# A sequence model of attention, GELU MLP and recurrent scan layers

A Trainium2 kernel in Tile, and a series of changes to it. Each change is traced through the code, then its result is given.

The kernel runs several layers one after another over a batch of eight, keeping the activations between layers in DRAM tiles. The operands of many products are split into a high and a low F32R part, and `mm3` sums each term as three matmuls into one PSUM tile. In `attention` one Python loop over `n` interleaves the work of batch pairs that lie 16 steps apart: PE writes the tiles of pool `pg`, and ScalarE and VectorE read them through closures that `posts = todo` hands to the next step. Softmax runs on VectorE, ScalarE and Pool, `flip` transposes the probabilities, and `pv` and `outproj` finish a pair. Tile's slot releases and tracked tile dependencies order the engines.

## The inputs

The reference program's inputs, by name, type and shape:

~~~text
x: float32 [8, 256, 512]
ctx_2048: float32 [8, 256, 512]
mask_1x1xSxS2_fc1: float32 [1, 1, 256, 256]
mask_Bx1xSxS2_ff1: float32 [8, 1, 256, 256]
L0_xattn_w_q: float32 [512, 512]
L0_xattn_w_k: float32 [512, 512]
L0_xattn_w_v: float32 [512, 512]
L0_xattn_w_o: float32 [512, 512]
L0_xattn_alpha: float32 []
L1_xattn_Wqkv0: float32 [3072, 256]
L1_xattn_Wqkv1: float32 [3072, 256]
L1_xattn_Winj0: float32 [3072, 256]
L1_xattn_Winj1: float32 [3072, 256]
L1_xattn_Wo: float32 [256, 1024]
L1_xattn_bo: float32 [256]
L1_xattn_r_w_bias: float32 [16, 64]
L2_xattn_ln1_s: float32 [512]
L2_xattn_ln1_b: float32 [512]
L2_xattn_w_qkv: float32 [512, 1536]
L2_xattn_b_qkv: float32 [1536]
L2_xattn_w_ao: float32 [512, 512]
L2_xattn_b_ao: float32 [512]
L2_xattn_ln2_s: float32 [512]
L2_xattn_ln2_b: float32 [512]
L2_xattn_w_q: float32 [512, 512]
L2_xattn_b_q: float32 [512]
L2_xattn_w_kv: float32 [512, 1024]
L2_xattn_b_kv: float32 [1024]
L2_xattn_w_co: float32 [512, 512]
L2_xattn_b_co: float32 [512]
L2_xattn_ln3_s: float32 [512]
L2_xattn_ln3_b: float32 [512]
L2_xattn_w1: float32 [512, 2048]
L2_xattn_b1: float32 [2048]
L2_xattn_w2: float32 [2048, 512]
L2_xattn_b2: float32 [512]
L3_xattn_ln1_w: float32 [512]
L3_xattn_ln1_b: float32 [512]
L3_xattn_ln2_w: float32 [512]
L3_xattn_ln2_b: float32 [512]
L3_xattn_maa_x: float32 [512]
L3_xattn_maa_w1: float32 [512, 160]
L3_xattn_maa_w2: float32 [5, 32, 512]
L3_xattn_maa_stack: float32 [1, 5, 512]
L3_xattn_time_decay: float32 [512]
L3_xattn_td_w1: float32 [512, 64]
L3_xattn_td_w2: float32 [64, 512]
L3_xattn_u: float32 [32, 16, 1]
L3_xattn_Wr: float32 [512, 512]
L3_xattn_Wk: float32 [512, 512]
L3_xattn_Wv: float32 [512, 512]
L3_xattn_Wg: float32 [512, 512]
L3_xattn_Wo: float32 [512, 512]
L3_xattn_gn_w: float32 [512]
L3_xattn_gn_b: float32 [512]
L3_xattn_ffn_maa_k: float32 [512]
L3_xattn_ffn_maa_r: float32 [512]
L3_xattn_Wfk: float32 [512, 512]
L3_xattn_Wfr: float32 [512, 512]
L3_xattn_Wfv: float32 [512, 512]
~~~

## The kernel

This version passes the check below. Parts that the changes do not touch are left out, as marked.

~~~python
import math
from contextlib import ExitStack
from itertools import chain
import numpy as _np
import concourse.bass as bass
import concourse.tile as tile
from concourse import mybir
from concourse._compat import with_exitstack
from concourse.masks import make_identity
F32 = mybir.dt.float32
F32R = mybir.dt.float32r
AF = mybir.ActivationFunctionType
ALU = mybir.AluOpType
AX = mybir.AxisListType
PSUM = bass.MemoryType.PSUM
DRAM = bass.MemoryType.DRAM
P = 128
SH = 256
H = 512
class K:
    def __init__(self, tc):
        self.tc = tc
        self.nc = tc.nc
        self.mark = {}
    def hi(self, eng, dst, src):
        nc = self.nc
        if eng == "a":
            nc.scalar.copy(dst, src)
        elif eng == "v":
            nc.vector.tensor_copy(dst, src)
        else:
            nc.gpsimd.tensor_scalar(dst, src, 1.0, 1.0, ALU.mult, ALU.mult)
    def lo(self, eng, dst, src, hi):
        nc = self.nc
        e = nc.vector if eng == "v" else nc.gpsimd
        e.tensor_tensor(dst, src, hi.bitcast(F32), ALU.subtract)
    def split(self, hi, lo, src, e1="a", e2="v"):
        self.hi(e1, hi, src)
        self.lo(e2, lo, src, hi)
    def mm3(self, ps, terms):
        n = len(terms)
        for i, (lh, ll, rh, rl) in enumerate(terms):
            self.nc.tensor.matmul(ps, lh, rh, start=(i == 0), stop=False)
            self.nc.tensor.matmul(ps, lh, rl, start=False, stop=False)
            self.nc.tensor.matmul(ps, ll, rh, start=False, stop=(i == n - 1))
def layer0(k, B, ident, xn, xT, cT, wq, wk, wv, woT, alpha, zout):
    tc, nc = k.tc, k.nc
    scale = 1.0 / math.sqrt(H)
    with ExitStack() as ctx:
        wp = ctx.enter_context(tc.tile_pool(name="l0w", bufs=1, reuse_waits="tile"))
        al = wp.tile([P, 1], F32, name="al0")
        nc.sync.dma_start(al, alpha.broadcast_to((P, 1)))
        MTh = wp.tile([P, 4, H], F32R, name="MTh"); MTl = wp.tile([P, 4, H], F32R, name="MTl")
        WVh = wp.tile([P, 4, H], F32R, name="WVh"); WVl = wp.tile([P, 4, H], F32R, name="WVl")
        gp = ctx.enter_context(tc.tile_pool(name="l0g", bufs=3, space=PSUM, reuse_waits="tile"))
        with tc.tile_pool(name="l0s", bufs=2, reuse_waits="tile") as sp:
            for (a, b, dh, dl) in ((wk, wq, MTh, MTl), (wv, woT, WVh, WVl)):
                hl = []
                for nm, src in (("a", a), ("b", b)):
                    f = sp.tile([P, 4, H], F32, tag="wf", name="wf")
                    nc.sync.dma_start(f, src.rearrange("(c p) h -> p c h", p=P))
                    h_ = sp.tile([P, 4, H], F32R, tag="wh" + nm, name="wh")
                    l_ = sp.tile([P, 4, H], F32R, tag="wl" + nm, name="wl")
# ... lines 64 to 67 left out
                for m in range(4):
                    ps = gp.tile([P, H], F32, tag="g", name="g")
                    k.mm3(ps, [(ah[:, c, m * P:m * P + P], alo[:, c, m * P:m * P + P], bh[:, c], bl[:, c]) for c in range(4)])
                    k.split(dh[:, m], dl[:, m], ps)
        ip = ctx.enter_context(tc.tile_pool(name="l0i", bufs=2, reuse_waits="tile"))
        sp = ctx.enter_context(tc.tile_pool(name="l0t", bufs=2, reuse_waits="tile"))
        s2 = ctx.enter_context(tc.tile_pool(name="l0sm", bufs=3, reuse_waits="tile"))
        pp = ctx.enter_context(tc.tile_pool(name="l0p", bufs=2, space=PSUM, reuse_waits="tile"))
        for bp in range(B // 2):
            b0 = 2 * bp
            xc = {}
            for nm, src in (("c", cT), ("x", xT)):
                f = ip.tile([P, 4, 2, SH], F32, tag="inf", name="inf")
                for c in range(4):
                    nc.sync.dma_start(f[:, c], src[b0:b0 + 2, c * P:c * P + P].rearrange("b p s -> p b s"))
                h_ = ip.tile([P, 4, 2, SH], F32R, tag=nm + "h", name="inh")
                l_ = ip.tile([P, 4, 2, SH], F32R, tag=nm + "l", name="inl")
# ... lines 85 to 89 left out
            tTh = sp.tile([P, 4, 2, SH], F32R, name="tTh"); tTl = sp.tile([P, 4, 2, SH], F32R, name="tTl")
            for m in range(4):
                ps = gp.tile([P, 2, SH], F32, tag="g", name="g")
                k.mm3(ps, [(MTh[:, c, m * P:m * P + P], MTl[:, c, m * P:m * P + P], ch[:, c], cl[:, c]) for c in range(4)])
                k.split(tTh[:, m], tTl[:, m], ps)
            for bb in range(2):
                b = b0 + bb
                uh = sp.tile([P, 2, H], F32R, name="uh"); ul = sp.tile([P, 2, H], F32R, name="ul")
                for st in range(2):
                    ps = gp.tile([P, H], F32, tag="g", name="g")
# ... lines 100 to 102 left out
                S = pp.tile([P, 2, SH], F32, tag="S", name="S")
# ... lines 104 to 106 left out
                mx = s2.tile([P, 2], F32, name="mx")
                nc.vector.tensor_reduce(mx, S, AX.X, ALU.max)
                nb = s2.tile([P, 2], F32, name="nb")
                nc.vector.tensor_scalar(nb, mx, -scale, None, ALU.mult)
                sm = s2.tile([P, 2], F32, name="sm")
                Pm = s2.tile([P, 2, SH], F32, name="Pm")
                for it in range(2):
                    nc.scalar.activation(Pm[:, it], S[:, it], AF.Exp, bias=nb[:, it:it + 1], scale=scale, accum_out=sm[:, it:it + 1])
                r = s2.tile([P, 2], F32, name="r")
                nc.vector.reciprocal(r, sm)
                ra = s2.tile([P, 2], F32, name="ra")
                nc.vector.tensor_scalar(ra, r, al, None, ALU.mult)
                T = pp.tile([P, 2, SH], F32, tag="T", name="T")
# ... lines 120 to 122 left out
                Th = s2.tile([P, 2, SH], F32R, name="Th"); Tl = s2.tile([P, 2, SH], F32R, name="Tl")
                k.split(Th, Tl, T)
                xr = s2.tile([P, 2, H], F32, name="xr")
                nc.sync.dma_start(xr, xn[b].rearrange("(t p) h -> p t h", p=P))
                z = s2.tile([P, 2, H], F32, name="z")
                for it in range(2):
                    ps = gp.tile([P, H], F32, tag="g", name="g")
# ... lines 130 to 133 left out
def layer1(k, B, ident, z, u, w, woT, bo, rwb, zout):
    tc, nc = k.tc, k.nc
    NP = 8
    NU = (B // 2) * NP
    ET = mybir.EngineType
    with ExitStack() as ctx:
        E = ctx.enter_context
        pool = lambda **a: E(tc.tile_pool(reuse_waits="tile", **a))
# ... lines 142 to 144 left out
        X2s = [cp.tile([P, 2, 2, 512], F32R, name=f"X2_{i}") for i in range(2)]
        K2s = [cp.tile([P, 2, 2, 512], F32R, name=f"K2_{i}") for i in range(2)]
        with tc.tile_pool(name="l1zz", bufs=1, reuse_waits="tile") as zzp:
            zz = zzp.tile([64, 512], F32, name="zz")
# ... lines 149 to 160 left out
        bot = op.tile([P, 2], F32, name="bot", bufs=1); nc.sync.dma_start(bot, bo)
        rb = op.tile([P, NP], F32, name="rb", bufs=1); nc.sync.dma_start(rb, rwb)
        ones = op.tile([P, P], F32, name="ones", bufs=1)
        nc.vector.memset(ones, 1.0)
        mean = op.tile([P, P], F32, name="mean", bufs=1)
        nc.vector.memset(mean, 1.0 / SH)
        sm = pool(name="l1s", bufs=2)
        dp = E(tc.tile_pool(name="l1d", bufs=2, space=DRAM))
# ... lines 169 to 173 left out
        def raw(bp, q):
            d = A.setdefault(bp, {})
            src, c = (z, u)[q // 2], q % 2
            f = d["f", q] = zp.tile([P, 2, 512], F32, tag="f", name="f", bufs=2)
            nc.sync.dma_start(f, src[2 * bp:2 * bp + 2, c * P:c * P + P].rearrange("b p l -> p b l"))
        def acts(bp, q):
            d = A[bp]
            f, c = d["f", q], q % 2
            h_ = zp.tile([P, 2, 512], F32R, tag=f"{q}h", name="zh")
            l_ = zp.tile([P, 2, 512], F32R, tag=f"{q}l", name="zl")
            k.split(h_, l_, f, "a", "v" if q % 2 or bp == 0 else "p")
            d[q] = h_, l_
            if q == 0:
                d["acc"] = ap_.tile([P, 2, 2, 512], F32, tag="acc", name="acc")
            if q < 2:
                nc.scalar.activation(d["acc"][:, c], f, AF.Identity, bias=bot[:, c:c + 1])
        def load_w(un, t):
            wf = U.setdefault(un, {})["wf", t] = wp.tile([P, 2, 2, 2, P], F32, tag="wf", name="wf")
            nc.sync.dma_start(wf, w[un % NP, :, t])
        def weights(un, t, eng="pp"):
            wf = U[un]["wf", t]
            wh = wp.tile([P, 2, 2, 2, P], F32R, tag="wh", name="wh", bufs=3)
            wl = wp.tile([P, 2, 2, 2, P], F32R, tag="wl", name="wl", bufs=3)
            for i in range(2):
                k.split(wh[:, i], wl[:, i], wf[:, i], *eng)
            U[un]["w", t] = wh, wl
        def gemm(un, t, i, part):
            d, a = U[un], A[un // NP]
            hs = slice(i * SH, i * SH + SH)
            if part == 0:
                d["g"] = pg.tile([P, 2, SH], F32, tag="g", name="g")
# ... lines 205 to 214 left out
            if i == 0:
                if t == 0:
                    d["X1"], d["X2"] = xp.tile([P, 2, 2, 512], F32R, tag="X1", name="X1"), X2s[un % 2]
                elif t == 1:
                    d["K1"], d["K2"] = xp.tile([P, 2, 2, 512], F32R, tag="K1", name="K1"), K2s[un % 2]
                else:
                    d["VT"] = vp.tile([P, 2, 512], F32, tag="VT", name="VT", bufs=1)
# ... lines 222 to 243 left out
        def turn_v(un, bb):
            d = U[un]
            ps = (p_s if bb else pg).tile([P, 4, P], F32, tag="s" if bb else "g", name="vt")
            for j in range(4):
                nc.tensor.transpose(ps[:, j], d["VT"][:, bb, j * P:j * P + P], ident)
            v = d["V", bb] = vp.tile([P, 4, P], F32, tag="V", name="V")
            posts.append((lambda: nc.scalar.copy(v, ps), None))
        def row_max(un, m):
            d = U[un]
            bb, h, it = m // 2 % 2, m % 2, m // 4
            if m == 0:
                d["mc"] = sm.tile([P, 4, 4], F32, name="mc")
            ps = p_s.tile([P, 512], F32, tag="s", name="s")
            nc.tensor.matmul(ps, d["X1"][:, bb, h, it * P:it * P + P], d["K1"][:, bb, h], start=True, stop=True)
            nc.vector.tensor_reduce(d["mc"][:, it, 2 * bb + h:2 * bb + h + 1], ps, AX.X, ALU.max)
        def max_rows(un):
            d = U[un]
            pm = p_s.tile([4, 512], F32, tag="s", name="pm")
            for it in range(4):
                nc.tensor.transpose(pm[:, it * P:it * P + P], d["mc"][:, it], ident)
            for bb in range(2):
                for h in range(2):
                    nc.scalar.copy(d["X2"][64:68, bb, h], pm)
        def probs(un, s):
# ... lines 268 to 270 left out
            if h == 0:
                d["P", s // 2] = ppl.tile([P, 2, 512], F32, tag="P", name="Pt")
            ps = p_t.tile([P, 512], F32, tag="t", name="t")
# ... lines 274 to 278 left out
        def pv(un, g):
            d = U[un]
            bb, j = divmod(g, 4)
            if j == 0:
                d["pav"] = p_a.tile([P, 512], F32, tag="av", name="pav")
            pav, Pt = d["pav"], d["P", g]
            for h in range(2):
                nc.tensor.matmul(pav[h * 64:h * 64 + 64], d["V", bb][:, j, h * 64:h * 64 + 64], Pt[:, h], start=(j == 0), stop=(j == 3))
            if j == 1:
                d["Q", bb] = ppl.tile([P, 2, 512], F32, tag="Q", name="Q", bufs=2)
                ins = nc.vector.tensor_tensor(d["Q", bb], d["P", g - 1], Pt, ALU.add)
                if un == NU - 1 and bb == 1:
                    k.mark["v"] = getattr(ins, "ins", ins)
            elif j > 1:
                nc.vector.tensor_tensor(d["Q", bb], d["Q", bb], Pt, ALU.add)
            if j == 3:
                av = d["av", bb] = ap_.tile([P, 512], F32, tag="av", name="av", bufs=3)
                posts.append((lambda: nc.scalar.copy(av, pav), None))
        def load_wo(un):
            U[un]["wof"] = op.tile([P, SH], F32, tag="wof", name="wof", bufs=1)
            nc.sync.dma_start(U[un]["wof"], woT[:, un % NP])
        def wo_split(un):
            wo = U[un]["wo"] = [op.tile([P, SH], F32R, tag=n, name=n) for n in ("woh", "wol")]
            k.split(*wo, U[un]["wof"], "p", "p")
        def sums(un):
            d = U[un]
            ps = p_s.tile([P, 512], F32, tag="s", name="psum")
            for i in range(4):
                nc.tensor.matmul(ps[32 * i:32 * i + 32], ones[:, :32], d["Q", i // 2][:, i % 2], start=True, stop=True, tile_position=(0, 32 * i))
            def spread():
                ss = ap_.tile([P, 512], F32, tag="av", name="ss", bufs=3)
                nc.scalar.copy(ss, ps)
                d1 = dp.tile([4, 512], F32, tag="d1", name="d1")
                for i in range(4):
                    nc.sync.dma_start(d1[i:i + 1], ss[32 * i:32 * i + 1])
                rr = sm.tile([P, 16], F32, tag="rr", name="rr")
# ... lines 315 to 317 left out
        def sums2(un):
            d = U[un]
            r2 = sm.tile([P, 16], F32, tag="r2", name="r2")
            nc.vector.reciprocal(r2, d["rr"])
            d2 = dp.tile([4, 512], F32, tag="d2", name="d2")
            nc.sync.dma_start(d2.rearrange("r (q c) -> (r q) c", c=16), r2)
            for bb in range(2):
                r_ = d["r", bb] = ap_.tile([P, 512], F32, tag="rb", name="rb_")
                for h in range(2):
                    nc.sync.dma_start(r_[64 * h:64 * h + 64], d2[2 * bb + h:2 * bb + h + 1].broadcast_to((64, 512)))
        def sums_now(un, bb):
            d = U[un]
            ps = p_s.tile([P, 8], F32, tag="s", name="sc")
# ... lines 331 to 333 left out
            r = sm.tile([P, 8], F32, tag="r2", name="r2")
            nc.vector.reciprocal(r, ps)
            D = ppl.tile([P, 2, 512], F32, tag="P", name="D")
# ... lines 337 to 340 left out
        def sums_now2(un, bb):
            d = U[un]
            D = d["D", bb]
            pr = d["r", bb] = p_s.tile([P, 512], F32, tag="s", name="pr")
            for h in range(2):
                nc.tensor.matmul(pr[64 * h:64 * h + 64], ones[:, :64], D[:, h], start=True, stop=True)
        def heads(un, bb, eng="ap"):
            d = U[un]
            an = d["av", bb]
            nc.vector.tensor_tensor(an, an, d["r", bb], ALU.mult)
            d["a", bb] = [ap_.tile([P, 512], F32R, tag=n, name=n, bufs=1) for n in ("ah", "al")]
            k.split(*d["a", bb], an, *eng)
        def outproj(un, bb, ot):
            d = U[un]
            acc = A[un // NP]["acc"]
            po = pg.tile([P, 512], F32, tag="g", name="po")
            os_ = slice(ot * P, ot * P + P)
            k.mm3(po, [(d["wo"][0][:, os_], d["wo"][1][:, os_], *d["a", bb])])
            posts.append((lambda: nc.vector.tensor_tensor(acc[:, ot, bb], acc[:, ot, bb], po, ALU.add), None))
        def centre(bp, bb):
            d = A[bp]
            acc = d["acc"]
            ps = p_s.tile([P, 512], F32, tag="s", name="mu")
            for ot in range(2):
                nc.tensor.matmul(ps, mean, acc[:, ot, bb], start=(ot == 0), stop=(ot == 1))
            s = d["sq", bb] = ppl.tile([P, 2, 512], F32, tag="P", name="sq")
            def post():
                for ot in range(2):
                    x = acc[:, ot, bb]
                    ins = nc.vector.tensor_tensor(x, x, ps, ALU.subtract)
                    if bb == ot == 0:
                        k.mark["v2"] = getattr(ins, "ins", ins)
                    nc.scalar.activation(s[:, ot], x, AF.Square)
            posts.append((None, post))
        def variance(bp, bb):
            d = A[bp]
            ps = p_s.tile([P, 4], F32, tag="s", name="va")
# ... lines 378 to 380 left out
            if bb == 0:
                d["va"] = sm.tile([P, 8], F32, tag="va", name="va", bufs=1)
            posts.append((None, lambda: nc.vector.tensor_copy(d["va"][:, 4 * bb:4 * bb + 4], ps)))
        def deviation(bp):
            va = A[bp]["va"]
            nc.scalar.activation(va, va, AF.Sqrt, bias=k.eps)
            nc.vector.reciprocal(va, va)
        def spread_dev(bp, bb):
            d = A[bp]
            D = d["D", bb] = ppl.tile([P, 2, 4, P], F32, tag="P", name="D")[:, 0]
            for it in range(4):
                nc.vector.tensor_scalar(D[:, it], ident, d["va"][:, 4 * bb + it:4 * bb + it + 1], None, ALU.mult)
        def normed(bp, bb):
            d = A[bp]
            ps = p_s.tile([P, 4, P], F32, tag="s", name="rs")
            nc.tensor.matmul(ps, ones, d["D", bb], start=True, stop=True)
            def post():
                for ot in range(2):
                    x = d["acc"][:, ot, bb]
                    nc.vector.tensor_tensor(x, x, ps.rearrange("p q c -> p (q c)"), ALU.mult)
                nc.sync.dma_start(zout[2 * bp + bb].rearrange("(t p) l -> p t l", p=P), d["acc"][:, :, bb])
# ... lines 402 to 528 left out
def ln_rows(k, pool, dst, src, n):
    nc = k.nc
    mv = pool.tile([P, n, 2], F32, tag="mv", name="mv")
    for i in range(n):
        st = pool.tile([P, 6], F32, tag="st", name="st")
        nc.vector.bn_stats(st, src[i])
        nc.vector.bn_aggr(mv[:, i], st)
    sd = pool.tile([P, n], F32, tag="sd", name="sd")
    nc.scalar.activation(sd, mv[:, :, 1], AF.Sqrt, bias=k.eps)
    rd = pool.tile([P, n], F32, tag="rd", name="rd")
# ... lines 539 to 541 left out
def attention(k, B, ident, xin, xout, wq, wk, wv, wo, bq, bk, bv, bo, lns, lnb, mask, kvT):
    tc, nc = k.tc, k.nc
    HD = 32
    scale = 1.0 / math.sqrt(HD)
    self_kv = kvT is None
    NB = B // 2
    with ExitStack() as ctx:
        E = ctx.enter_context
        sp = E(tc.tile_pool(name="atp", bufs=4, reuse_waits="tile"))
        ip = E(tc.tile_pool(name="ati", bufs=1, reuse_waits="tile"))
        sm = E(tc.tile_pool(name="atm", bufs=4, reuse_waits="tile"))
        cp = E(tc.tile_pool(name="atc", bufs=1, reuse_waits="tile"))
        hl = E(tc.tile_pool(name="ath", bufs=1, reuse_waits="tile"))
        cp2 = E(tc.tile_pool(name="atd", bufs=1, reuse_waits="tile"))
        qp = E(tc.tile_pool(name="atq", bufs=2, reuse_waits="tile"))
        xp = E(tc.tile_pool(name="atx", bufs=2, reuse_waits="tile"))
        pg = E(tc.tile_pool(name="atg", bufs=2, space=PSUM, reuse_waits="tile"))
        p_s = E(tc.tile_pool(name="ats", bufs=2, space=PSUM, reuse_waits="tile"))
        p_a = E(tc.tile_pool(name="ata", bufs=1, space=PSUM, reuse_waits="tile"))
        S, masks = {}, {}
        def load_in(bp):
            d = S[bp] = {}
            xi = d["xi"] = ip.tile([P, 4, H], F32, tag="xi", name="xi")
            for bb in range(2):
                nc.sync.dma_start(xi[:, 2 * bb:2 * bb + 2], xin[2 * bp + bb].rearrange("(t p) e -> p t e", p=P))
        def get_mask(b):
            key = b if mask.shape[0] > 1 else 0
            if key not in masks:
                n = 2 if mask.shape[0] > 1 else 1
                m = xp.tile([P, 2, SH], F32, tag="mk", name="mk", bufs=n)
                nc.sync.dma_start(m, mask[key].rearrange("(t p) j -> p t j", p=P))
                c = xp.tile([P, 2, SH], F32, tag="mc", name="mc", bufs=n)
# ... lines 574 to 577 left out
        def row(nm, a):
            t = ip.tile([P, H], F32, name=nm)
            nc.sync.dma_start(t, a.broadcast_to((P, H)))
            return t
        def col(nm, a):
            t = cp2.tile([P, 4], F32, name=nm)
            nc.sync.dma_start(t, a)
            return t
        s_, b_ = row("lns", lns), row("lnb", lnb)
        def pre(eng, ins):
            if eng in k.mark:
                tc.add_manual_dep(k.mark[eng], getattr(ins, "ins", ins).name, mybir.DependencyInfo(mybir.DependencyClass.NoSync, mybir.DependencyReason.DATA))
        def weight(name, src):
            h_, l_ = [(cp2 if name == "wv" else cp).tile([P, 4, H], F32R, name=name + e) for e in "hl"]
            s3 = src.rearrange("(c p) n -> p c n", p=P)
            for c0 in (0, 2):
                f = sp.tile([P, 2, H], F32, tag="T", name="wst")
# ... lines 595 to 601 left out
        W = {}
        def stats(bp, tks):
            d = S[bp]
            if "mv" not in d:
                d["mv"] = sm.tile([P, 4, 2], F32, tag="mv", name="mv", bufs=2)
            for tk in tks:
                st = sm.tile([P, 6], F32, tag="st", name="st")
# ... lines 609 to 611 left out
            if 3 in tks:
                d["sd"] = sm.tile([P, 4], F32, tag="sd", name="sd", bufs=2)
# ... lines 614 to 616 left out
        def norm(bp, tks):
            d = S[bp]
            if 0 in tks:
                d["rd"] = sm.tile([P, 4], F32, tag="rd", name="rd", bufs=2)
# ... lines 621 to 629 left out
        def turn(bp, tk):
            d = S[bp]
            if tk == 0:
                d["x"] = [hl.tile([P, 4, 512], F32R, tag=n, name=n) for n in ("xh", "xl")]
                if self_kv:
                    d["kv"] = d["x"]
            ps = pg.tile([P, 4, P], F32, tag="g", name="g")
            for c in range(4):
                nc.tensor.transpose(ps[:, c], d["xi"][:, tk, c * P:c * P + P], ident)
            sl = slice(tk * P, tk * P + P)
            h_, l_ = d["x"][0][:, :, sl], d["x"][1][:, :, sl]
            return lambda: k.hi("a", h_, ps), lambda: k.lo("v", l_, ps, h_)
        def load_kv(bp, c):
            d = S[bp]
            if c == 0:
                d["kv"] = [xp.tile([P, 4, 2, SH], F32R, tag=n, name=n, bufs=1).rearrange("p c b s -> p c (b s)") for n in ("kh", "kl")]
            f = xp.tile([P, 2, SH], F32, tag="kf", name="kf")
            nc.sync.dma_start(f, kvT[2 * bp:2 * bp + 2, c * P:c * P + P].rearrange("b p s -> p b s"))
            return None, lambda: k.split(d["kv"][0][:, c], d["kv"][1][:, c], f.rearrange("p b s -> p (b s)"), "p", "p")
        def qk(bp, t, nm):
            d = S[bp]
            xh, xl = d["x"] if nm == "q" else d["kv"]
            os_ = slice(t * P, t * P + P)
            ps = pg.tile([P, 2, SH], F32, tag="g", name="g")
            k.mm3(ps, [(W[nm][0][:, c, os_], W[nm][1][:, c, os_], xh[:, c], xl[:, c]) for c in range(4)])
            T = d[nm, t] = qp.tile([96, 2, 4, SH], F32R, tag=nm, name=nm)
            bias = q_ if nm == "q" else k_
            r0 = 64 if nm == "q" else 32
            def act():
                for h in range(4):
                    hs = slice(32 * h, 32 * h + 32)
                    nc.scalar.activation(T[0:32, :, h], ps[hs], AF.Identity, bias=bias[hs, t:t + 1])
            def rest():
                for h in range(4):
                    hs = slice(32 * h, 32 * h + 32)
                    nc.vector.scalar_tensor_tensor(T[r0:r0 + 32, :, h], ps[hs], bias[hs, t:t + 1], T[0:32, :, h].bitcast(F32), ALU.add, ALU.subtract)
                for bb in range(2):
                    k.hi("p", T[96 - r0:128 - r0, bb], T[0:32, bb].bitcast(F32))
            return act, rest
        def value(bp, tk):
            d = S[bp]
            sl = slice(tk * P, tk * P + P)
            ps = pg.tile([P, H], F32, tag="g", name="g")
            k.mm3(ps, [(d["kv"][0][:, c, sl], d["kv"][1][:, c, sl], W["v"][0][:, c], W["v"][1][:, c]) for c in range(4)])
            V = d["v", tk] = xp.tile([P, H], F32, tag="V", name="V", bufs=8)
            return lambda: nc.scalar.copy(V, ps), None
        def outproj(bp, tk):
            d = S[bp]
            b, r0 = 2 * bp + tk // 2, tk % 2 * P
            sl = slice(tk * P, tk * P + P)
            ps = pg.tile([P, H], F32, tag="g", name="g")
            for c in range(4):
                nc.tensor.matmul(ps, d["av", c][:, sl], W["o"][:, c], start=(c == 0), stop=(c == 3))
            xr = d["xr", tk]
            def post():
                nc.vector.tensor_tensor(xr, xr, ps, ALU.add)
                nc.scalar.dma_start(xout[b, r0:r0 + P], xr)
            return None, post
        def load_xr(bp, tk):
            b, r0 = 2 * bp + tk // 2, tk % 2 * P
            xr = S[bp]["xr", tk] = xp.tile([P, H], F32, tag="xr", name="xr")
            nc.sync.dma_start(xr, xin[b, r0:r0 + P])
            return None, lambda: nc.gpsimd.tensor_tensor(xr, xr, bot, ALU.add)
        def scores(u):
            bp, t, bb, hp = u
            d = S[bp]
            ps = d["S", u] = p_s.tile([P, 2, 2, SH], F32, tag="S", name="S")
            for h2 in range(2):
                for it in range(2):
                    h = 2 * hp + h2
                    nc.tensor.matmul(ps[:, h2, it], d["q", t][:, bb, h, it * P:it * P + P], d["k", t][:, bb, h], start=True, stop=True)
        def soft(u):
            bp, t, bb, hp = u
            d = S[bp]
            m, c = get_mask(2 * bp + bb)
            T = d["T", u] = sp.tile([P, 2, 2, SH], F32, tag="T", name="T")
            nc.vector.tensor_tensor(T, d["S", u], m.unsqueeze(1).broadcast_to((P, 2, 2, SH)), ALU.mult)
            mx = sm.tile([P, 4], F32, tag="mx", name="mx")
            for i in range(4):
                sl = T[:, i // 2, i % 2]
                nc.vector.tensor_tensor_reduce(sl, sl, c[:, i % 2], 1.0, -3.0e38, ALU.add, ALU.max, mx[:, i:i + 1])
            nb = sm.tile([P, 4], F32, tag="nb", name="nb")
            nc.vector.tensor_scalar(nb, mx, -scale, None, ALU.mult)
            sums = d["sums", u] = sm.tile([P, 4], F32, tag="sums", name="sums")
            for i in range(4):
                sl = T[:, i // 2, i % 2]
                nc.scalar.activation(sl, sl, AF.Exp, bias=nb[:, i:i + 1], scale=scale, accum_out=sums[:, i:i + 1])
        def scale_p(u):
            d = S[u[0]]
            r = sm.tile([P, 4], F32, tag="r", name="r")
            nc.vector.reciprocal(r, d["sums", u])
            for i in range(4):
                sl = d["T", u][:, i // 2, i % 2]
                nc.gpsimd.tensor_scalar(sl, sl, r[:, i:i + 1], 1.0, ALU.mult, ALU.mult)
        def flip(u, h2):
            d = S[u[0]]
            Tp = p_a.tile([P, 2, SH], F32, tag="T", name="Tp")
            for jt in range(2):
                for it in range(2):
                    nc.tensor.transpose(Tp[:, jt, it * P:it * P + P], d["T", u][:, h2, it, jt * P:jt * P + P], ident)
            PT = d["PT", u, h2] = xp.tile([P, 2, SH], F32, tag="PT", name="PT", bufs=6)
            nc.scalar.copy(PT, Tp)
        def pv(u):
            bp, t, bb, hp = u
            if hp == 0:
                return
            d = S[bp]
            if bb == 0:
                d["av", t] = xp.tile([P, 512], F32, tag="av", name="av", bufs=6)
            pa = p_a.tile([P, SH], F32, tag="av", name="pa")
            for jt in range(2):
                for h in range(4):
                    o = t * P + 32 * h
                    nc.tensor.matmul(pa[32 * h:32 * h + 32], d["v", 2 * bb + jt][:, o:o + 32], d["PT", (bp, t, bb, h // 2), h % 2][:, jt],
                                     start=(jt == 0), stop=(jt == 1), tile_position=(0, 32 * h))
            nc.scalar.activation(d["av", t][:, bb * SH:bb * SH + SH], pa, AF.Identity, bias=v_[:, t:t + 1])
        unit = lambda n: (n // 16, n % 16 // 4, n % 4 // 2, n % 2)
        NS = 16 * NB
        posts = []
        for n in range(-13, NS + 13):
            todo = []
# ... lines 751 to 764 left out
            for bp in range(NB):
# ... lines 766 to 773 left out
                if r in (-12, -11):
                    stats(bp, (0, 1) if r == -12 else (2, 3))
                if -10 <= r < -6:
                    norm(bp, (r + 10,))
                if r == -6 and bp == 0:
                    W["v"] = weight("wv", wv)
                    W["o"] = cp2.tile([P, 4, H], F32, name="wot")
                    nc.sync.dma_start(W["o"], wo.rearrange("(c p) n -> p c n", p=P))
                    bot = cp2.tile([P, H], F32, name="bot")
                    nc.sync.dma_start(bot, bo.broadcast_to((P, H)))
                if not self_kv and -8 <= r < -4:
                    todo.append(load_kv(bp, r + 8))
                if r == -6:
                    todo += [turn(bp, tk) for tk in range(4)]
                if -6 < r < 10 and r % 2:
                    todo.append(qk(bp, (r + 5) // 4, "kq"[r % 4 // 2]))
                if r in (-4, -2, 0, 2):
                    todo.append(value(bp, r // 2 + 2))
                o = (20, 21, 22, 23) if last else (20, 22, 24, 28)
                if r + 2 in o:
                    todo.append(load_xr(bp, o.index(r + 2)))
                if r in o:
                    todo.append(outproj(bp, o.index(r)))
            if 2 < n <= NS + 2:
                flip(unit(n - 3), 1)
            if 3 < n <= NS + 3:
                pv(unit(n - 4))
            posts = todo
        for _, f in posts:
            f()
def mlp(k, B, ident, xin, xout, w1, b1, w2, b2, lns, lnb):
    tc, nc = k.tc, k.nc
    NB = B // 2
    with ExitStack() as ctx:
        E = ctx.enter_context
        cp = E(tc.tile_pool(name="mlc", bufs=1, reuse_waits="tile"))
        st = E(tc.tile_pool(name="mlst", bufs=3, reuse_waits="tile"))
        xp = E(tc.tile_pool(name="mlx", bufs=1, reuse_waits="tile"))
        sm = E(tc.tile_pool(name="mlm", bufs=4, reuse_waits="tile"))
        hp = E(tc.tile_pool(name="mlh", bufs=3, reuse_waits="tile"))
        pg = E(tc.tile_pool(name="mlg", bufs=4, space=PSUM, reuse_waits="tile"))
        p_o = E(tc.tile_pool(name="mlo", bufs=1, space=PSUM, reuse_waits="tile"))
        rows = lambda x, bp: x[2 * bp:2 * bp + 2].rearrange("b (t p) e -> p (b t) e", p=P)
        X, W1, W2, q_ = {}, {}, {}, []
        def load(dst, src):
            if q_:
                with tc.issue_after(q_[-1]):
                    ins = nc.sync.dma_start(dst, src)
            else:
                ins = nc.sync.dma_start(dst, src)
            q_.append(getattr(ins, "ins", ins))
        def load_in(bp):
            X["xi"] = xp.tile([P, 4, H], F32, tag="xi", name="xi")
            load(X["xi"], rows(xin, bp))
        def normed(bp):
            ln_rows(k, sm, [X["xi"][:, tk] for tk in range(4)], [X["xi"][:, tk] for tk in range(4)], 4)
        def turn(bp, tk):
            if tk == 0:
                X[bp] = [xp.tile([P, 4, 512], F32R, tag=n, name=n, bufs=2) for n in ("xh", "xl")]
            ps = pg.tile([P, 4, P], F32, tag="g", name="g")
            for c in range(4):
                nc.tensor.transpose(ps[:, c], X["xi"][:, tk, c * P:c * P + P], ident)
            xa = hp.tile([P, 4, P], F32, tag="gl", name="xa", bufs=2)
            for c in range(4):
                nc.scalar.activation(xa[:, c], ps[:, c], AF.Identity, bias=b_[:, c:c + 1], scale=s_[:, c:c + 1])
            k.split(X[bp][0][:, :, tk * P:tk * P + P], X[bp][1][:, :, tk * P:tk * P + P], xa, "p", "v")
        load_in(0)
        s_ = cp.tile([P, 4], F32, name="s_")
        load(s_, lns)
        b_ = cp.tile([P, 4], F32, name="b_")
        load(b_, lnb)
        b1t = cp.tile([P, 16], F32, name="b1t")
        load(b1t, b1)
        def weight1(q):
            W1[q] = [cp.tile([P, 4, 512], F32R, name=f"w1{e}{q}") for e in "hl"]
            for c0 in (0, 2):
                f = st.tile([P, 2, 512], F32, tag="w", name="wst")
                load(f, w1.rearrange("(c p) n -> p c n", p=P)[:, c0:c0 + 2, q * 512:q * 512 + 512])
                for c in (c0, c0 + 1):
                    k.split(W1[q][0][:, c], W1[q][1][:, c], f[:, c - c0], "a", "v")
        def weight2(f0):
            W2[f0] = [cp.tile([P, 2, H], F32R, name=f"w2{e}{f0}") for e in "hl"]
            f = st.tile([P, 2, 512], F32, tag="w", name="wst")
            load(f, w2.rearrange("(c p) n -> p c n", p=P)[:, 2 * f0:2 * f0 + 2])
            for c in range(2):
                k.split(W2[f0][0][:, c], W2[f0][1][:, c], f[:, c], "a", "p")
# ... lines 860 to 863 left out
        b2t = cp.tile([P, H], F32, name="b2t")
        load(b2t, b2.broadcast_to((P, H)))
        for bp in range(NB):
            xh, xl = X[bp]
            po = [p_o.tile([P, H], F32, tag=f"o{tk}", name="po") for tk in range(4)]
            def second(f, hh, hl):
                wh, wl = (w[:, f % 2] for w in W2[f // 2])
                for tk in range(4):
                    sl = slice(tk * P, tk * P + P)
                    for q, (a, b) in enumerate(((hh, wh), (hh, wl), (hl, wh))):
                        nc.tensor.matmul(po[tk], a[:, sl], b, start=(f == 0 and q == 0), stop=(f == 15 and q == 2))
            prev = []
            for f in range(16):
                ps = pg.tile([P, 512], F32, tag="g", name="g")
# ... lines 878 to 880 left out
                g = hp.tile([P, 512], F32, tag="gl", name="gl", bufs=2)
                nc.scalar.activation(g, ps, AF.Gelu_apprx_tanh, bias=b1t[:, f:f + 1])
                hh = hp.tile([P, 512], F32R, tag="hh", name="hh")
                hl = hp.tile([P, 512], F32R, tag="hl", name="hl")
# ... lines 885 to 899 left out
                if f == 6:
                    xr = xp.tile([P, 4, H], F32, tag="xr", name="xr")
# ... lines 902 to 909 left out
def shift(k, dst, xa, st):
    nc = k.nc
    nc.vector.tensor_tensor(dst[:, :, 1:], xa[:, :, :SH - 1], xa[:, :, 1:], ALU.subtract)
    nc.vector.tensor_tensor(dst[:, :, 0], st, xa[:, :, 0], ALU.subtract)
def pmul(k, dst, a, b, op=ALU.mult):
    k.nc.gpsimd.tensor_tensor(dst, a, b, op)
def layer3a(k, B, ident, xin, gout, oout, st0, s0, w):
    tc, nc = k.tc, k.nc
    with ExitStack() as ctx:
        E = ctx.enter_context
        cp = E(tc.tile_pool(name="tmc", bufs=1, reuse_waits="tile"))
        pg = E(tc.tile_pool(name="tmg", bufs=5, space=PSUM, reuse_waits="tile"))
        def const(nm, a):
            t = cp.tile(list(a.shape), F32, name=nm)
            nc.sync.dma_start(t, a)
            return t
        xp = E(tc.tile_pool(name="tmx", bufs=2, reuse_waits="tile"))
        ap_ = E(tc.tile_pool(name="tma", bufs=2, reuse_waits="tile"))
        bp_ = E(tc.tile_pool(name="tmb", bufs=3, reuse_waits="tile"))
        sm = E(tc.tile_pool(name="tms", bufs=4, reuse_waits="tile"))
        p_o = E(tc.tile_pool(name="tmo", bufs=1, space=PSUM, reuse_waits="tile"))
        p_r = E(tc.tile_pool(name="tmr", bufs=2, space=PSUM, reuse_waits="tile"))
        vd = E(tc.tile_pool(name="tmd", bufs=2, space=DRAM))
        def load_x(b):
            xi = xp.tile([P, 2, H], F32, tag="xi", name="xi")
            nc.sync.dma_start(xi, xin[b].rearrange("(t p) e -> p t e", p=P))
            return xi
# ... lines 937 to 942 left out
        f = xp.tile([P, 2, H], F32, tag="xi", name="f3")
        nc.sync.dma_start(f[:, 0], w["maa_w2"][0:4].rearrange("f d e -> (f d) e"))
        nc.sync.dma_start(f[0:32, 1], w["maa_w2"][4])
        m2h = cp.tile([P, 2, H], F32R, name="m2h")
        m2l = cp.tile([P, 2, H], F32R, name="m2l")
# ... lines 948 to 951 left out
        WR = {n: const(n, rows(n)) for n in ("Wv", "Wk", "Wr", "Wg")}
# ... lines 953 to 956 left out
        def mix(b, j):
# ... lines 958 to 960 left out
            for c2 in range(2):
                ps = pg.tile([P, 2, SH], F32, tag="g", name="g")
# ... lines 963 to 968 left out
        def mixed(b, j):
            d, x = S[b], ap_.tile([P, 4, SH], F32, tag="mx", name="mx", bufs=3)
# ... lines 971 to 976 left out
        def project(b, n, j, c2):
            ps = pg.tile([P, 2, SH], F32, tag="g", name="g")
# ... lines 979 to 984 left out
        def keep(b, nm, n, j, c2):
            if c2 == 0:
                S[b][nm] = ap_.tile([P, 4, SH], F32, tag=nm, name=nm)
            nc.scalar.copy(S[b][nm][:, 2 * c2:2 * c2 + 2], project(b, n, j, c2))
        def proj(b, r):
            d = S.setdefault(b, {})
            if r == -6:
                d["xi"] = xi0 if b == 0 else load_x(b)
                d["s"] = ap_.tile([P, 4, 16], F32, name="sT", bufs=3)
# ... lines 994 to 997 left out
            elif r == -4:
                xi, xa = d["xi"], ap_.tile([P, 4, SH], F32, name="xa")
                d["xa"] = xa
                for it in range(2):
                    ps = pg.tile([P, 4, P], F32, tag="g", name="g")
# ... lines 1003 to 1006 left out
            elif r == -3:
                xa, sx = d["xa"], ap_.tile([P, 4, SH], F32, name="sx")
# ... lines 1009 to 1011 left out
                x = ap_.tile([P, 4, SH], F32, tag="mx", name="mx", bufs=3)
# ... lines 1013 to 1015 left out
                for q, (o0, n) in enumerate(((0, 128), (128, 32))):
                    ps = pg.tile([P, SH], F32, tag="g", name="g")
                    for c in range(4):
                        nc.tensor.matmul(ps[:n], m1[:, c, o0:o0 + n], x[:, c], start=(c == 0), stop=(c == 3))
                    t = xp.tile([P, SH], F32, tag="t", name="t")
                    nc.scalar.activation(t[:n], ps[:n], AF.Tanh)
                    d["xt"].append(t)
            elif r == -2:
                xxh = ap_.tile([P, 2, SH], F32R, name="xxh", bufs=2)
                xxl = ap_.tile([P, 2, SH], F32R, name="xxl", bufs=2)
# ... lines 1026 to 1034 left out
            elif r == 1:
                mixed(b, 0)
                keep(b, "v", "Wv", 2, 1)
                d["vv"] = vd.tile([512, SH], F32, tag="v", name="v")
# ... lines 1039 to 1050 left out
            elif r == 5:
                mixed(b, 4)
                ps = pg.tile([P, SH], F32, tag="g", name="g")
                for q in range(4):
                    nc.tensor.matmul(ps[:64], t1[:, q], d["x", 1][:, q], start=(q == 0), stop=(q == 3))
                d["xw"] = xp.tile([P, SH], F32, tag="t", name="t")
                nc.scalar.activation(d["xw"][:64], ps[:64], AF.Tanh)
                keep(b, "r", "Wr", 3, 1)
            elif r == 6:
                wT = d["w"] = ap_.tile([P, 4, SH], F32, name="wT")
                for c2 in range(2):
                    ps = pg.tile([P, 2, SH], F32, tag="g", name="g")
# ... lines 1063 to 1069 left out
            if r in (6, 7):
                if r == 6:
                    d["g"] = xp.tile([P, 4, SH], F32, tag="g", name="g", bufs=1)
# ... lines 1073 to 1075 left out
        def load_A(b, c):
            A = S[b]["A", c] = bp_.tile([P, 16, SH], F32, tag="A", name="A", bufs=3)
            for h in range(8):
                row = c * P + h * 16
                nc.sync.dma_start(A[16 * h:16 * h + 16], S[b]["vv"][row:row + 16].unsqueeze(0).broadcast_to((16, 16, SH)))
        def kv(b, c, q):
            A = S[b]["A", c][:, 8 * q:8 * q + 8]
            pmul(k, A, A, S[b]["k"][:, c].unsqueeze(1).broadcast_to((P, 8, SH)))
        def bonus(b, c):
            d = S[b]
            rw = d["rw", c] = p_r.tile([P, 2, SH], F32, tag="rw", name="rw")
            nc.scalar.copy(rw[:, 0], d["r"][:, c])
            nc.scalar.copy(rw[:, 1], d["w"][:, c])
            ruk = xp.tile([P, SH], F32, tag="ruk", name="ruk")
            nc.vector.scalar_tensor_tensor(ruk, rw[:, 0], u_[:, c:c + 1], d["k"][:, c], ALU.mult, ALU.mult)
            pc = pg.tile([P, SH], F32, tag="g", name="pc")
            nc.tensor.matmul(pc, hsum, ruk, start=True, stop=True)
            d["pc", c] = pc
        def scan(b, c, q):
            d = S[b]
            A = d["A", c][:, 8 * q:8 * q + 8]
# ... lines 1097 to 1100 left out
            R = d["R", c, q] = bp_.tile([P, 8, SH], F32, tag="R", name="R", bufs=2)
            nc.vector.tensor_scalar(R[:, :, 0], s_, d["r"][:, c, 0:1], None, ALU.mult)
            nc.vector.tensor_tensor(R[:, :, 1:], A[:, :, :SH - 1], r_[:, 1:].unsqueeze(1).broadcast_to((P, 8, SH - 1)), ALU.mult)
        def reduce(b, c, q):
            d = S[b]
            if q == 0:
                d["po", c] = p_o.tile([P, SH], F32, tag="o", name="po")
                cv = d["cv", c] = xp.tile([P, SH], F32, tag="cv", name="cv")
# ... lines 1109 to 1113 left out
            if q == 1:
                for g in range(4):
                    nc.tensor.matmul(po[32 * g:32 * g + 32], pm[:, g], cv, start=False, stop=True, tile_position=(0, 32 * g))
                oT = d["oT", c] = xp.tile([P, SH], F32, tag="oT", name="oT")
                nc.scalar.copy(oT, po)
        def store(b, c):
            pt = pg.tile([P, 2, P], F32, tag="g", name="pt")
            for it in range(2):
                nc.tensor.transpose(pt[:, it], S[b]["oT", c][:, it * P:it * P + P], ident)
            if c == 0:
                S[b]["on"] = xp.tile([P, 2, H], F32, tag="xi", name="on")
# ... lines 1125 to 1131 left out
        NS = 8 * B
# ... lines 1133 to 1151 left out
def layer3b(k, B, ident, xin, gin, oin, xout, st0, w):
    tc, nc = k.tc, k.nc
    NB = B // 2
    with ExitStack() as ctx:
        E = ctx.enter_context
        pool = lambda **a: E(tc.tile_pool(reuse_waits="tile", **a))
# ... lines 1158 to 1164 left out
        S = {}
        def load(bp, tk):
            d = S.setdefault(bp, {})
            b, ts_ = 2 * bp + tk // 2, slice(tk % 2 * P, tk % 2 * P + P)
            o = d["o", tk] = xp.tile([P, 32, 16], F32, tag="og", name="og", bufs=3)
            nc.sync.dma_start(o.rearrange("p h j -> p (h j)"), oin[b, ts_])
            gT = d["g", tk] = xp.tile([P, 4, P], F32, tag="gT", name="gT", bufs=3)
            nc.sync.dma_start(gT, gin[b].rearrange("(c p) t -> p c t", p=P)[:, :, ts_])
            if tk == 0:
                d["x1"] = xp.tile([P, 4, H], F32, tag="x1", name="x1")
# ... lines 1175 to 1177 left out
        def const(nm, a):
            t = cp.tile(list(a.shape), F32, name=nm)
            nc.sync.dma_start(t, a)
            return t
# ... lines 1182 to 1185 left out
        WR = {}
        def weight(n):
            h_ = wp.tile([P, 4, H], F32R, name=n + "h")
            l_ = wp.tile([P, 4, H], F32R, name=n + "l")
            for c0 in (0, 2):
                f = xp.tile([P, 2, H], F32, tag="wst", name="wst")
# ... lines 1192 to 1197 left out
        def norm(bp, tk):
# ... lines 1199 to 1201 left out
            mu = sm.tile([P, 32], F32, tag="mu", name="mu")
# ... lines 1203 to 1205 left out
            sq = xp.tile([P, 32, 16], F32, tag="sq", name="sq")
            nc.scalar.activation(sq, o, AF.Square)
            va = sm.tile([P, 32], F32, tag="va", name="va")
            nc.vector.tensor_reduce(va, sq, AX.X, ALU.add)
            nc.scalar.activation(va, va, AF.Sqrt, bias=k.eps, scale=1.0 / 16)
            rv = sm.tile([P, 32], F32, tag="rv", name="rv")
# ... lines 1212 to 1214 left out
            ps = pf.tile([P, 4, P], F32, tag="f", name="f")
            for c in range(4):
                nc.tensor.transpose(ps[:, c], of[:, c * P:c * P + P], ident)
            y = d["y", tk] = xp.tile([P, 4, P], F32, tag="y", name="y")
# ... lines 1219 to 1221 left out
        def outp(bp, tk):
# ... lines 1223 to 1225 left out
            if tk == 0:
                d["xa"] = xp.tile([P, 4, 2, SH], F32, tag="xa", name="xa")
            ps = pf.tile([P, H], F32, tag="f", name="f")
# ... lines 1229 to 1231 left out
            xn = xp.tile([P, H], F32, tag="xn", name="xn")
            ln_rows(k, sm, [xn], [x1], 1)
            ps = pf.tile([P, 4, P], F32, tag="f", name="f")
# ... lines 1235 to 1249 left out
        def mixes(bp):
            d = S[bp]
            xa = d["xa"]
            d["hl"] = [[yp.tile([P, 4, 2, SH], F32R, tag=f"m{e}{m}", name="mx", bufs=1) for e in "hl"] for m in range(2)]
            for c in range(4):
                sx = yp.tile([P, 2, SH], F32, tag="sx", name="sx")
                shift(k, sx, xa[:, c], stt[:, 2 * bp:2 * bp + 2, c])
                for m, f in enumerate((fk, fr)):
                    t = yp.tile([P, 2, SH], F32, tag="t", name="t", bufs=3)
# ... lines 1259 to 1261 left out
        def back(bp):
            d = S[bp]
            (ah, al), (bh, bl) = d["hl"]
            kkh = yp.tile([P, 4, 2, SH], F32R, tag="kkh", name="kkh", bufs=1)
            kkl = yp.tile([P, 4, 2, SH], F32R, tag="kkl", name="kkl", bufs=1)
            for c in range(4):
                cs = slice(c * P, c * P + P)
                ps = pg.tile([P, 2, SH], F32, tag="g", name="g")
                k.mm3(ps, [(WR["Wfk"][0][:, q, cs], WR["Wfk"][1][:, q, cs], ah[:, q], al[:, q]) for q in range(4)])
                t = yp.tile([P, 2, SH], F32, tag="t", name="t", bufs=3)
# ... lines 1272 to 1275 left out
            for tk in range(4):
                bb, ts_ = tk // 2, slice(tk % 2 * P, tk % 2 * P + P)
                ps = pg.tile([P, H], F32, tag="g", name="g")
                k.mm3(ps, [(bh[:, q, bb, ts_], bl[:, q, bb, ts_], WR["Wfr"][0][:, q], WR["Wfr"][1][:, q]) for q in range(4)])
                rr = yp.tile([P, H], F32, tag="rr", name="rr")
                nc.scalar.activation(rr, ps, AF.Sigmoid)
                yield
                ps = pg.tile([P, H], F32, tag="g", name="g")
# ... lines 1284 to 1288 left out
        def weave(*gens):
            n = max(g[1] for g in gens)
            for i in range(n):
                for g, m in gens:
                    for _ in range((i + 1) * m // n - i * m // n):
                        next(g, None)
# ... lines 1295 to 1301 left out
def tile_kernel(ctx, tc, *aps):
    a = dict(zip(_ORDER, aps))
    B = 8
    nc = tc.nc
    k = K(tc)
    cp = ctx.enter_context(tc.tile_pool(name="const", bufs=1))
    ident = cp.tile([P, P], F32, name="ident")
    make_identity(nc, ident)
    k.eps = cp.tile([P, 1], F32, name="eps")
    nc.vector.memset(k.eps, 1e-5)
    dp = ctx.enter_context(tc.tile_pool(name="scratch", bufs=1, space=DRAM))
    xs = [dp.tile([B, SH, H], F32, name=f"x{i}") for i in range(5)]
    gs = dp.tile([B, H, SH], F32, name="gs")
    os_ = dp.tile([B, SH, H], F32, name="os")
# ... lines 1316 to 1327 left out
def _layouts(i):
# ... lines 1329 to 1336 left out
    B = x.shape[0]
# ... lines 1338 to 1368 left out
_ORDER = []
def kernel(**inputs):
# ... lines 1371 to 1377 left out
    for name, v in _layouts(inputs).items():
# ... lines 1379 to 1381 left out
        args.append(nc.dram_tensor(f"in_{name}_dram", v.shape, _mybir.dt.from_np(v.dtype), kind="ExternalInput").ap())
    _ORDER.append("out")
    args.append(nc.dram_tensor("out_0_dram", (8, SH, H), F32, kind="ExternalOutput").ap())
# ... lines 1385 to 1389 left out
~~~

## The check

Each version is built for the chip and then run in the instruction-level simulator with its race detector on. The run must end, and the outputs must be finite and agree with the reference within bounds. A version can fail by a data race (a PSUM bank conflict among them), a semaphore race, a deadlock, NaN or inf, wrong values, a read of memory that it has not written, or a refusal by the build. The simulator fills memory that was never written with NaN and refuses most reads of bytes that still belong to an earlier tile. Tile gives a tile its slot at its first write; tiles of one tag take their slots in the order in which the code first writes them, while other ready work may be reordered; a deadlock over slots is found when the kernel is built.

## Change 1, to the kernel above

~~~diff
--- before.py
+++ after.py
@@ -747,6 +747,9 @@
         NS = 16 * NB
         posts = []
         for n in range(-13, NS + 13):
+            if n == -4:
+                ET = mybir.EngineType
+                E(tc.manual_schedule(engines={ET.PE, ET.DVE, ET.Pool, ET.Activation, ET.SP}))
             todo = []
             for f, _ in posts:
                 if f:
@@ -783,13 +786,15 @@
                     nc.sync.dma_start(bot, bo.broadcast_to((P, H)))
                 if not self_kv and -8 <= r < -4:
                     todo.append(load_kv(bp, r + 8))
-                if r == -6:
-                    todo += [turn(bp, tk) for tk in range(4)]
-                if -6 < r < 10 and r % 2:
-                    todo.append(qk(bp, (r + 5) // 4, "kq"[r % 4 // 2]))
-                if r in (-4, -2, 0, 2):
-                    todo.append(value(bp, r // 2 + 2))
-                o = (20, 21, 22, 23) if last else (20, 22, 24, 28)
+                if r in (-6, -5):
+                    todo += [turn(bp, 2 * r + 12), turn(bp, 2 * r + 13)]
+                if r in (-4, -1, 3, 7):
+                    todo.append(qk(bp, (r + 5) // 4, "q"))
+                if r in (-3, 1, 5, 9):
+                    todo.append(qk(bp, (r + 3) // 4, "k"))
+                if r in (-2, 0, 2, 4):
+                    todo.append(value(bp, r // 2 + 1))
+                o = (20, 21, 22, 23) if last else (20, 22, 24, 30)
                 if r + 2 in o:
                     todo.append(load_xr(bp, o.index(r + 2)))
                 if r in o:
~~~

The change puts `attention` under `tc.manual_schedule` for five engines from `n == -4`, splits `turn` into pairs, and moves `qk`, `value` and the fourth `outproj` to other steps. Two things are to be checked: whether every `pg` tile finds one of two slots freed by work not queued behind its own wait, and whether the six `av` slots cover the tiles live until `outproj` at step 30.

`turn`, `qk`, `value` and `outproj` each take one `pg` tile, and their readers reach the next step through `posts = todo`, ahead of its new calls. Steps -6 and -5 take two tiles each. `qk` stands at -4, -3, -1, 1, 3, 5, 7, 9 and `value` at -2, 0, 2, 4. `outproj` at 20, 22, 24, 30 meets 4, 6, 8 of the next pair and -2 of the one after. No step takes more than two, so each tile follows a slot of an earlier step, whose readers are already written.

`pv` first writes `av` tiles at steps 5, 9, 13, 17, and the next pair's at 21, 25, 29. `outproj` at 30 reads all four old ones, so the tile of step 29 is the seventh on six slots. Its `nc.scalar.activation` ends step 29 on ScalarE and waits for PE. That `outproj` needs `av` data complete at step 19 and a `pg` slot from step 28, whose `act` opened step 29. `flip`'s `nc.scalar.copy(PT, Tp)` is also ahead of the activation. The blocked ScalarE work is therefore nothing `outproj` waits on, and its reads free four slots.

Verdict: it passes the check.

Result: the version passed the check.

## Change 2, on top of change 1

~~~diff
--- before.py
+++ after.py
@@ -671,7 +671,7 @@
             sl = slice(tk * P, tk * P + P)
             ps = pg.tile([P, H], F32, tag="g", name="g")
             k.mm3(ps, [(d["kv"][0][:, c, sl], d["kv"][1][:, c, sl], W["v"][0][:, c], W["v"][1][:, c]) for c in range(4)])
-            V = d["v", tk] = xp.tile([P, H], F32, tag="V", name="V", bufs=8)
+            V = d["v", tk] = xp.tile([P, H], F32, tag="V", name="V", bufs=6)
             return lambda: nc.scalar.copy(V, ps), None
         def outproj(bp, tk):
             d = S[bp]
@@ -735,7 +735,7 @@
                 return
             d = S[bp]
             if bb == 0:
-                d["av", t] = xp.tile([P, 512], F32, tag="av", name="av", bufs=6)
+                d["av", t] = xp.tile([P, 512], F32, tag="av", name="av", bufs=7)
             pa = p_a.tile([P, SH], F32, tag="av", name="pa")
             for jt in range(2):
                 for h in range(4):
~~~

The change reduces the `V` tag in `attention` from eight buffers to six and raises the `av` tag from six to seven. Two things are to be checked: whether each reused `V` slot has its last `pv` read ahead of the next pair's `value` copy in the fixed order, and whether seven `av` slots cover the tiles live until the last `outproj` of a pair.

The closure `nc.scalar.copy(V, ps)` runs one step after its `value`, at steps -1, 1, 3 and 5 of a pair. `pv` reads the first two `V` tiles last at step 17 and the other two at step 19. The next pair's copies fall on 15, 17, 19 and 21. With six slots, the copies of 15 and 17 use the two slots this pair does not hold, and those of 19 and 21 use the slots last read at 17. The pair after copies at 31 and 33 into slots last read at 19. Every wait of these copies for a `V` slot points to a PE read of an earlier step.

`pv` first writes `av` tiles at 5, 9, 13, 17, then 21, 25, 29, 33. The last `outproj`, at 30, reads the first four, so 4 + 3 = 7 tiles are live before it, and the eighth is first written at 33. Seven slots cover them. Each tile of either tag is 512 F32, 2 KiB per partition: two `V` buffers fewer and one `av` more leave the pool 2 KiB smaller than in the version it starts from.

Verdict: it passes the check.

Result: the version passed the check.

## Change 3, to the kernel above

~~~diff
--- before.py
+++ after.py
@@ -747,6 +747,9 @@
         NS = 16 * NB
         posts = []
         for n in range(-13, NS + 13):
+            if n == -4:
+                ET = mybir.EngineType
+                E(tc.manual_schedule(engines={ET.PE, ET.DVE, ET.Pool, ET.Activation, ET.SP}))
             todo = []
             for f, _ in posts:
                 if f:
~~~

The change enters `tc.manual_schedule` for five engines at `n == -4` in `attention`, leaving the steps and their written order as they were. Two things are to be checked: whether the four `turn` calls of one step can take the two `pg` slots in written order without a circular wait, and whether the single `kh` and `kl` slots are released by `qk` before `load_kv` blocks work that `qk` needs.

At step -6, `todo += [turn(bp, tk) for tk in range(4)]` asks for four `pg` tiles from two buffers. For the second pair this is n = 10, inside the manual order. The readers `k.hi("a", h_, ps)` on ScalarE and `k.lo("v", l_, ps, h_)` on VectorE are written in step 11. Still in step 10 stands `flip(unit(n - 3), 1)`: transposes on PE, then `nc.scalar.copy(PT, Tp)` on ScalarE.

The tiles of tk 0 and 1 hold 2 of 2 slots. On PE, the transposes of tk 2 wait for `k.hi` of tk 0. On ScalarE, that `k.hi` is behind `flip`'s copy. The copy waits for `flip`'s transposes, and those are behind tk 2 on PE. The circle is closed. Since tk 2 has yet to read `xi`, a tag with one slot, the following pair's `load_in` waits as well.

`load_kv` at -8 leaves its Pool `k.split` to -7, which is step 9 of the pair before, where the last `qk` reads `kh` and `kl`. The `pg` slot of that `qk` is freed by ScalarE and VectorE, so these slots have no part in the circle.

Verdict: it deadlocks.

Result: the version deadlocked.

~~~text
DeadlockException: Deadlock detected!
Tile xi_14861 (needed by I-14862, InstDMACopy from kernel.py::566) is waiting for a slot of tag 'xi' (without tag= or offset=, a tile's tag is its name) of pool 'ati' (bufs=1); all of that tag's slots are held by xi_13846.
Tile g_14277 (needed by I-14278, InstMatmult from kernel.py::638) is waiting for a slot of tag 'g' (without tag= or offset=, a tile's tag is its name) of pool 'atg' (bufs=2); all of that tag's slots are held by g_14267, g_14272.
If the tiles on a line above must be live at the same time, raise bufs= for their tag or give some of them another tag.
  line 1388, in kernel: with _tile.TileContext(nc) as tc:
~~~

## Change 4, on top of change 2

~~~diff
--- before.py
+++ after.py
@@ -747,9 +747,6 @@
         NS = 16 * NB
         posts = []
         for n in range(-13, NS + 13):
-            if n == -4:
-                ET = mybir.EngineType
-                E(tc.manual_schedule(engines={ET.PE, ET.DVE, ET.Pool, ET.Activation, ET.SP}))
             todo = []
             for f, _ in posts:
                 if f:
~~~

The change removes `tc.manual_schedule` from `attention`, returning its order to the automatic scheduler while the moved steps, six `V` buffers and seven `av` buffers stay. Two things are to be checked: whether every wait for a `V`, `av` or `pg` slot can be met in the order the scheduler chooses, and whether every ordering the steps need is a tracked tile dependency rather than the manual order.

In written order the `value` copies fall on steps -1, 1, 3, 5 and the last `pv` reads of `V` on 17 and 19. The next pair's third copy, the first to need one of this pair's slots, falls on 19, after the reads of 17. `av` tiles start at 5, 9, 13, 17, 21, 25, 29; `outproj` at 30 frees four before the eighth at 33. A step takes at most two `pg` tiles, and their readers are written ahead of the next step's calls.

Tiles of a tag are first written in written order. For the earliest written instruction still unissued, everything ahead of it has issued, so these counts leave it a slot that no later tile can have taken. Reordering cannot strand these three tags.

The data pass through pool tiles: `nc.scalar.copy(V, ps)` to `pv`, the `av` activation to `outproj`, the `turn` transposes to `k.hi` and `k.lo`. Tile tracks each read and write of a tile, releases a slot only after all its accessors, and generates the semaphores. The removed lines fixed an issue order and supplied none of these dependencies.

Verdict: it passes the check.

Result: the version passed the check.
